# A change to a kernel

A Trainium2 kernel in raw Bass. Each change is traced through the code before it is run; then its result is given, and at the end why.

## The inputs

From the reference program:

~~~python
kernel_name = 'mk_decoder_preln_d1_seqx_r2_f2cef7'
~~~

The reference program's inputs, by name, type and shape:

~~~text
x: float32 [8, 224, 512]
ctx_1024: float32 [8, 750, 512]
mask_1x1xSxS2_fk0: float32 [1, 1, 224, 750]
L0_attn_qkv_w: float32 [1536, 512]
L0_attn_proj_w: float32 [512, 512]
L0_attn_proj_b: float32 [512]
L0_attn_curvature: float32 [1, 4, 1, 1]
L0_xattn_Wq: float32 [512, 512]
L0_xattn_bq: float32 [512]
L0_xattn_Wk: float32 [512, 512]
L0_xattn_bk: float32 [512]
L0_xattn_Wv: float32 [512, 512]
L0_xattn_bv: float32 [512]
L0_xattn_Wo: float32 [512, 512]
L0_xattn_bo: float32 [512]
L0_ffn_w_q: float32 [512, 2048]
L0_ffn_bn_gamma: float32 [2048]
L0_ffn_bn_beta: float32 [2048]
L0_ffn_keys: float32 [8, 128, 2, 128]
L0_ffn_down_embed: float32 [16384, 512]
L0_ffn_up_embed: float32 [16384, 512]
~~~

## The kernel

This version passes the check below. Parts that the changes do not touch are left out, as marked.

~~~python
from contextlib import ExitStack
import concourse.bass as bass
from concourse import mybir
F32 = mybir.dt.float32
U32 = mybir.dt.uint32
ALU = mybir.AluOpType
ACT = mybir.ActivationFunctionType
AX_X = mybir.AxisListType.X
B, S, D = 8, 224, 512
SC = 750
H, HD = 16, 32
N_SDPA, N_HYP, N_COS = 6, 4, 6
N_DOT = N_SDPA + N_COS
HEADS = (*range(N_SDPA), *range(N_SDPA + N_HYP, H), *range(N_SDPA, N_SDPA + N_HYP))
P = 128
KC = D // P
TT = 112
NT = S // TT
CT, NC = 125, SC // 125
HC = SC // 2
HB = 3 * TT
NU = NT * H
HYW = TT + S
LN_EPS = 1e-5
NEG = -3.0e38
SQRT_HD = float(HD) ** 0.5
def spread(ap, axis, n):
    ap = ap.unsqueeze(axis)
    shape = list(ap.shape)
    shape[axis] = n
    return ap.to_broadcast(shape)
class Steps:
    def __init__(self, sem, per):
        self.sem, self.per = sem, per
    def at(self, b, n):
        return b * self.per + n
# ... lines 37 to 42 left out
NQ = NU // 4
TURNS = [0]
for turn_tile, _ in SELF_QUADS:
    TURNS.append(TURNS[-1] + turn_tile + 1)
# ... lines 47 to 66 stand in the diff
            return ctx.enter_context(nc.sbuf_tensor(name, shape, dt))
        def psum(name, shape):
# ... lines 69 to 71 left out
        def steps(name, per):
            return Steps(sem(name), per)
        w_qkv = sb("w_qkv", [P, KC, 3 * D])
# ... lines 75 to 81 left out
        bo = sb("bo", [P, D])
        bq = sb("bq", [P, KC])
# ... lines 84 to 89 left out
        ident = sb("ident", [P, P])
        causal = sb("causal", [TT, S])
        minus_half = sb("minus_half", [TT, NT])
        half = sb("half", [TT, 2 * NT * N_NORM])
# ... lines 94 to 98 left out
        x_in = sb("x_in", [TT, NT, D])
        ctx_t = sb("ctx_t", [P, KC, SC])
        k_t = sb("k_t", [P, KC, SC])
        v_c = sb("v_c", [CT, NC, D])
        x_b = sb("x_b", [TT, NT, D])
        x_n = sb("x_n", [TT, NT, D])
        act_t = sb("act_t", [P, KC, S])
        stats = sb("stats", [TT, NT, 6])
        mean_var = sb("mean_var", [TT, NT, 2])
        var_eps = sb("var_eps", [TT, NT])
        rstd = sb("rstd", [TT, NT])
# ... lines 110 to 115 left out
        q_t = sb("q_t", [P, KC, S])
# ... lines 117 to 129 left out
        row_sums = sb("row_sums", [TT, 2, NU])
        inv_sum = sb("inv_sum", [NU, TT])
        head_rows = sb("head_rows", [NU, NT * KC, P])
        x1 = sb("x1", [TT, NT, D])
        x2 = x1
        ps_s = [psum(f"ps_s{i}", [P, 2, 512]) for i in range(2)]
        bank = [ps_s[0][:, 0, :], ps_s[0][:, 1, :], ps_s[1][:, 0, :], ps_s[1][:, 1, :]]
        ps_t = [psum(f"ps_t{i}", [P, 512]) for i in range(2)]
        ps_o = psum("ps_o", [P, 512])
        ps_y = psum("ps_y", [P, 512])
# ... lines 140 to 147 left out
        w_k_in = sem("w_k_in")
        w_qkv_in = [sem(f"w_qkv_in{part}") for part in range(3)]
# ... lines 150 to 152 left out
        powers_ready = sem("powers_ready")
        x_loaded = steps("x_loaded", 16)
# ... lines 155 to 162 stand in the diff
        in_ready = steps("in_ready", NT)
        act_tr = steps("act_tr", NT)
        act_ready = steps("act_ready", 3 * NT)
        k_done = steps("k_done", 2 * KC)
        k_ready = steps("k_ready", 2 * KC)
        qkv_done = steps("qkv_done", 3 * NT)
        rot_parts = steps("rot_parts", 2 * NT)
        rot_ready = steps("rot_ready", 2 * NT)
        vs_ready = steps("vs_ready", NT)
# ... lines 172 to 177 left out
        q_turned = steps("q_turned", 2 * NT)
# ... lines 179 to 194 left out
        sum_tr = steps("sum_tr", 2)
        inv_ready = steps("inv_ready", 2)
        inv_spread_done = steps("inv_spread_done", 2 * NT)
        proj_done = steps("proj_done", 2 * NT)
        x1_ready = steps("x1_ready", NT)
        x1b_ready = steps("x1b_ready", 1)
        v_done = steps("v_done", NC)
        v_ready = steps("v_ready", NC)
        q2_done = steps("q2_done", KC)
        q2_ready = [steps(f"q2_ready{i}", KC // 2) for i in range(2)]
# ... lines 205 to 209 left out
        cpt_ready = steps("cpt_ready", 2 * NU)
        cpv_done = steps("cpv_done", NQ)
        co_ready = steps("co_ready", NQ)
        x2_ready = steps("x2_ready", NT)
        x2_stored = steps("x2_stored", 16)
        def head_rows_of(h):
# ... lines 216 to 221 stand in the diff
        x2_v = x2_dram.rearrange("(b t p) d -> b p t d", p=TT, t=NT)
# ... lines 223 to 225 left out
        last = B - 1
        block = ctx.enter_context(nc.Block())
        @block.sync
        def _(sp):
            def weight(dst, src, loaded):
                sp.dma_start(dst[:], src.rearrange("(c p) n -> p c n", p=P)).then_inc(loaded, 16)
# ... lines 232 to 256 left out
            sp.wait_ge(x2_stored.sem, 16 * (B + 1))
        @block.tensor
        def _(pe):
            def turn_in(b, t):
                pe.wait_ge(xn_ready.sem, xn_ready.at(b, t + 1))
                out = (ps_y, ps_o)[t]
                for c in range(KC):
# ... lines 264 to 293 stand in the diff
                    pe.wait_ge(k_ready.sem, k_ready.at(b, g))
                out = bank[3] if g == 7 else ps_y
                for kc in range(KC):
                    mm = nc.tensor.matmul(out[:, 0:HC], w_k[:, kc, c * P:(c + 1) * P],
                                          ctx_t[:, kc, part * HC:(part + 1) * HC],
                                          start=(kc == 0), stop=(kc == KC - 1))
                mm.then_inc(k_done.sem, 1)
# ... lines 301 to 326 stand in the diff
                    pe.wait_ge(arg_ready.sem, arg_ready.at(b, N_HYP))
                for c in (KC - 1, KC):
                    for hh in range(N_HYP):
                        rows = head_rows_of(hh)
                        mm = nc.tensor.matmul(bank[hh][0:TT, 0:nk], q_s[rows, c, t * TT:(t + 1) * TT],
                                              keys_t[rows, c, 0:nk], start=(c == KC - 1), stop=(c == KC))
                mm.then_inc(hyp_done.sem, 1)
            def spread_sums(b, k):
# ... lines 335 to 345 stand in the diff
                if kc == KC - 1:
                    mm.then_inc(proj_done.sem, 1)
# ... lines 348 to 354 stand in the diff
                for kc in range(KC):
                    mm = nc.tensor.matmul(ps_y[0:CT, :], ctx_t[:, kc, j * CT:(j + 1) * CT], w_v[:, kc, :],
                                          start=(kc == 0), stop=(kc == KC - 1))
                mm.then_inc(v_done.sem, 1)
            def cross_out(prev, t):
                pe.wait_ge(act_ready.sem, act_ready.at(prev, 2 * NT + t + 1))
# ... lines 361 to 367 stand in the diff
                t, c = SELF_QUADS[s]
                nk = (t + 1) * TT
                if s == 0:
                    pe.wait_ge(arg_ready.sem, arg_ready.at(b, N_HYP * NT))
                else:
                    pe.wait_ge(s_shifted.sem, s_shifted.at(b, 4 * s))
                for i in range(4):
                    rows = head_rows_of(i)
                    mm = nc.tensor.matmul(bank[i][0:TT, 0:nk], q_s[rows, c, t * TT:(t + 1) * TT],
                                          keys_t[rows, c, 0:nk], start=True, stop=True)
                mm.then_inc(s_done.sem, 1)
# ... lines 379 to 410 left out
            def cross_turn(b, u):
                pe.wait_ge(cp_ready.sem, cp_ready.at(b, u + 1))
                for i in range(2):
                    if u >= 1:
                        pe.wait_ge(cpt_ready.sem, cpt_ready.at(b, 2 * u - 1 + i))
                    for j in range(3):
                        o = (3 * i + j) * CT
                        mm = nc.tensor.transpose(ps_t[i][0:CT, j * TT:(j + 1) * TT], ring[:, u % NRING, o:o + CT],
                                                 ident[0:TT, 0:TT])
                    mm.then_inc(cp_tr.sem, 1)
            def cross_weigh(b, q):
# ... lines 422 to 425 left out
                for j in range(NC):
                    if j % 3 == 0:
                        pe.wait_ge(cpt_ready.sem, cpt_ready.at(b, 8 * q + 6 + j // 3 + 1))
                    for i in range(4):
                        h = q // NT * 4 + i
                        mm = nc.tensor.matmul(out_rows(i), v_c[:, j, h * HD:(h + 1) * HD],
                                              prob_t[0:CT, i, j * TT:(j + 1) * TT], start=(j == 0),
                                              stop=(j == NC - 1))
                mm.then_inc(cpv_done.sem, 1)
            def fill(b, s, prev):
# ... lines 436 to 443 stand in the diff
                pe.wait_ge(k_ready.sem, k_ready.at(b, 6))
                if prev is not None:
                    pe.wait_ge(cs_masked.sem, cs_masked.at(prev, NU))
                hyp_scores(b, 0)
                if prev is not None:
# ... lines 449 to 463 stand in the diff
                    if 2 <= s < N_SDOT // 4:
                        self_scores(b, s)
                    fill(b, s, prev)
                    if 1 <= s <= NQ:
# ... lines 468 to 476 stand in the diff
                    for kc in range(KC):
                        project(bank[t], w_proj, t, kc)
                for g in (6, 7):
                    keys_group(b, g)
                for t in range(NT):
                    pe.wait_ge(xn_ready.sem, xn_ready.at(b, NT + t + 1))
                    for c in range(KC):
                        mm = nc.tensor.transpose(ps_t[t][:, c * TT:(c + 1) * TT], x_n[:, t, c * P:(c + 1) * P],
                                                 ident[0:TT, 0:TT])
                    mm.then_inc(act_tr.sem, 1)
                pe.wait_ge(act_ready.sem, act_ready.at(b, 2 * NT))
                pe.wait_ge(k_ready.sem, k_ready.at(b, 2 * KC))
                for c in range(KC):
                    for kc in range(KC):
                        mm = nc.tensor.matmul(bank[c][:, 0:S], w_q[:, kc, c * P:(c + 1) * P], act_t[:, kc, :],
                                              start=(kc == 0), stop=(kc == KC - 1))
                    mm.then_inc(q2_done.sem, 1)
            def cross(b, following):
# ... lines 495 to 499 left out
                for q in range(NQ):
                    if q >= 2:
                        cross_weigh(b, q - 2)
                    for half in range(2):
# ... lines 504 to 509 left out
                        if q >= 1:
                            cross_turn(b, u + 1)
            pe.wait_ge(pool_consts, 2)
            for t in range(NT):
# ... lines 514 to 524 stand in the diff
            middle(0, None)
            with pe.Fori(0, B - 1) as b:
                cross(b, b + 1)
# ... lines 528 to 534 left out
            spread_sums(last, 1)
            for t in range(NT):
                cross_out(last, t)
        @block.vector
# ... lines 539 to 557 stand in the diff
                                      src[:, 0:KC * TT].rearrange("p (c n) -> p c n", c=KC)).then_inc(ready.sem, 1)
            def rotate(b, r):
                t, part = r // 2, r % 2
                dve.wait_ge(qkv_done.sem, qkv_done.at(b, r + 1))
                if r >= 1:
# ... lines 563 to 578 stand in the diff
                                        AX_X, ALU.add).then_inc(sq_used.sem, 1)
            def close_sums(b):
                nc.vector.drain()
                nc.vector.tensor_tensor(sums[:], sums[:], spread(norm_add[:], 1, 2 * NT), ALU.add)\
                    .then_inc(sums_ready.sem, 1)
            def factors(b):
# ... lines 585 to 623 left out
            def values_out(b, j):
                dve.wait_ge(v_done.sem, v_done.at(b, j + 1))
                nc.vector.tensor_tensor(v_c[:, j, :], ps_y[0:CT, :], bv[0:CT, :], ALU.add)\
# ... lines 627 to 633 stand in the diff
                for t in range(NT):
# ... lines 635 to 641 stand in the diff
                    dve.wait_ge(x1b_ready.sem, x1b_ready.at(b, 1))
                dve.wait_ge(proj_done.sem, proj_done.at(b, NT + t + 1))
                nc.vector.tensor_tensor(x2[:, t, :], ps_y[0:TT, :], x_b[:, t, :], ALU.add)\
                    .then_inc(x2_ready.sem, 1)
            def hyp_arg(b, g):
                t, hh = g // N_HYP, g % N_HYP
                nk = (t + 1) * TT
                dve.wait_ge(hyp_done.sem, hyp_done.at(b, t + 1))
                nc.vector.tensor_scalar(hyp_part(arg, t, hh), by_tile(bank[hh][0:TT, 0:nk]),
                                        neg_curv[0:TT, hh:hh + 1], 1.0 + 1e-7, ALU.mult, ALU.max)\
                    .then_inc(arg_ready.sem, 1)
            def shift(b, u):
# ... lines 654 to 663 left out
                nc.vector.tensor_tensor_reduce(by_tile(rows_s[:, u % NSELF, 0:nk]), src,
                                               by_tile(causal_of(t)), -1.0, 3.4e38,
                                               ALU.add, ALU.min, neg_max[:, u:u + 1]).then_inc(s_shifted.sem, 1)
            def turned(b, s):
                t, c = SELF_QUADS[s]
                if s >= 2:
                    dve.wait_ge(pv_done.sem, pv_done.at(b, s - 1))
                for j in range(t + 1):
                    dve.wait_ge(p_tr.sem, p_tr.at(b, TURNS[s] + j + 1))
                    nc.vector.tensor_copy(prob_s[:, s % 2, j], ps_t[j][0:TT, 0:4 * TT]
                                          .rearrange("p (i n) -> p i n", i=4)).then_inc(pt_ready.sem, 1)
            def fill(b, s, prev):
# ... lines 676 to 688 stand in the diff
                if prev is not None:
# ... lines 690 to 729 stand in the diff
                cols = slice(part * HC, (part + 1) * HC)
                dve.wait_ge(cs_done.sem, cs_done.at(b, 2 * q + part + 1))
                if u >= NRING and part == 0:
                    dve.wait_ge(cp_tr.sem, cp_tr.at(b, 2 * (u + 2 - NRING)))
                nc.vector.scalar_tensor_tensor(ring[:, u % NRING:u % NRING + 2, cols], ps_s[pair][0:TT, :, 0:HC],
                                               1.0 / SQRT_HD, spread(mask[:, t, cols], 1, 2), ALU.mult, ALU.mult)\
                    .then_inc(cs_masked.sem, 1)
            def shifted(b, u):
                t = cross_unit(u)[0]
                dve.wait_ge(cs_masked.sem, cs_masked.at(b, u // 4 * 4 + u % 4 // 2 + 3))
                dve.sem_inc(passed_dve, 1)
# ... lines 741 to 764 stand in the diff
            nc.vector.memset(norm_add[:], 0.0)
            dve.wait_ge(tables_in, 16 * 8)
            nc.vector.tensor_scalar(neg_curv[:], curv[:], -1.0, None, ALU.mult)
            nc.vector.reciprocal(inv_curv[:], curv[:])
            nc.vector.drain()
            nc.vector.tensor_copy(norm_add[:, N_COS:], inv_curv[0:TT, :])
# ... lines 771 to 777 stand in the diff
            nc.vector.drain()
# ... lines 779 to 788 stand in the diff
        @block.scalar
        def _(act):
            for dst, src in ((rot_cos, a["rot_cos"].rearrange("(t p) d -> p t d", p=TT)),
# ... lines 792 to 795 left out
                act.dma_start(dst[:], src).then_inc(tables_in, 16)
# ... lines 797 to 801 left out
            def values(b, t):
                act.wait_ge(qkv_done.sem, qkv_done.at(b, 2 * NT + t + 1))
                nc.scalar.copy(v_s[:, t, :], ps_y[0:TT, :]).then_inc(vs_ready.sem, 1)
            def keys_out(b, g):
                act.wait_ge(k_done.sem, k_done.at(b, g + 1))
                c, part = g // 2, g % 2
                src = bank[3] if g == 7 else ps_y
                nc.scalar.activation(k_t[:, c, part * HC:(part + 1) * HC], src[:, 0:HC], ACT.Identity,
                                     bias=bk[:, c:c + 1]).then_inc(k_ready.sem, 1)
# ... lines 811 to 821 left out
            def front(b, q, place):
                if b is None or (q, place) not in FRONT_ACT:
                    return
                stage, part = FRONT_ACT[q, place]
                if stage == "values":
                    values(b, part)
                elif stage == "keys_out":
                    keys_out(b, part)
                else:
                    queries_turned(b, part)
# ... lines 832 to 835 left out
            def cross_quad_out(b, q):
                act.wait_ge(cpv_done.sem, cpv_done.at(b, q + 1))
                nc.scalar.copy(q_t[:, q // NT, q % NT * TT:(q % NT + 1) * TT], ps_o[:, 0:TT]).then_inc(co_ready.sem, 1)
            def middle(b):
                for u in range(NU):
# ... lines 841 to 850 left out
                    nc.scalar.activation(row, row, ACT.Exp,
                                         bias=neg_max[:, u:u + 1], scale=-1.0,
                                         accum_out=row_sums[:, 0, t * H + h:t * H + h + 1]).then_inc(p_ready.sem, 1)
                    if u >= 8 and u % 4 == 3:
                        self_out(b, u // 4 - 2)
                for s in (NQ - 2, NQ - 1):
                    self_out(b, s)
                for g in (6, 7):
                    keys_out(b, g)
                for c in range(0, KC, 2):
                    act.wait_ge(q2_done.sem, q2_done.at(b, c + 1))
                    nc.scalar.activation(q_t[:, c, :], bank[c][:, 0:S], ACT.Identity, bias=bq[:, c:c + 1])\
                        .then_inc(q2_ready[0].sem, 1)
            def cross_exp(b, u):
                t, h = cross_unit(u)
                act.wait_ge(cs_shifted.sem, cs_shifted.at(b, u + 1))
                row = ring[:, u % NRING, :]
                nc.scalar.activation(row, row, ACT.Exp, bias=neg_max[:, u:u + 1], scale=-1.0,
                                     accum_out=row_sums[:, 1, t * H + h:t * H + h + 1]).then_inc(cp_ready.sem, 1)
            def cross_turned(b, u):
                for i in range(2):
                    act.wait_ge(cp_tr.sem, cp_tr.at(b, 2 * u + i + 1))
                    if u >= 4 and u % 4 == 0 and i == 0:
                        act.wait_ge(cpv_done.sem, cpv_done.at(b, u // 4))
# ... lines 875 to 894 stand in the diff
                    front(0, q, place)
            middle(0)
            with act.Fori(0, B - 1) as b:
                cross(b, b + 1)
                middle(b + 1)
            cross(B - 1, None)
        @block.gpsimd
        def _(pool):
            nc.gpsimd.memset(ident[:], 0.0).then_inc(pool_consts, 1)
# ... lines 904 to 907 left out
            def masks():
# ... lines 909 to 911 left out
                nc.gpsimd.affine_select(out=head_rows[:].rearrange("r k (g d) -> r k g d", d=HD),
                                        in_=head_rows[:].rearrange("r k (g d) -> r k g d", d=HD),
                                        compare_op=ALU.not_equal, fill=1.0, base=0,
                                        pattern=[[-4, NT * KC], [-1, 4], [0, HD]], channel_multiplier=1)
# ... lines 916 to 926 stand in the diff
                        .then_inc(rot_ready.sem, 1)
                    pool.wait_ge(rot_ready.sem, rot_ready.at(b, r + 1))
                    heads = qk[:, r, N_SDPA * HD:D]
                    nc.gpsimd.tensor_tensor(squares[:, r % 2, :], heads, heads, ALU.mult).then_inc(sq_ready.sem, 1)
                pool.wait_ge(sums_ready.sem, sums_ready.at(b, 1))
                nc.gpsimd.tensor_tensor(norms[:].rearrange("p r h -> p (r h)"), sums[:].rearrange("p r h -> p (r h)"),
                                        half[:], ALU.pow).then_inc(norms_ready.sem, 1)
            def middle(b, prev):
                pool.wait_ge(arg_ready.sem, arg_ready.at(b, N_HYP * NT))
                pool.sem_inc(passed_pool, 1)
                nc.gpsimd.tensor_scalar(hyp, arg, 1.0, None, ALU.add).then_inc(arg1_ready.sem, 1)
                pool.wait_ge(hyp_root_ready.sem, hyp_root_ready.at(b, 1))
                nc.gpsimd.tensor_tensor(hyp, hyp, arg, ALU.add).then_inc(hyp_sum_ready.sem, 1)
                pool.wait_ge(hyp_ln_ready.sem, hyp_ln_ready.at(b, 1))
                pool.sem_inc(passed_pool, 1)
                for hh in range(N_HYP):
                    part = hyp[:, :, hh * TT:(hh + 1) * TT]
                    last = nc.gpsimd.tensor_scalar(part, part, root_inv_curv[0:TT, hh:hh + 1], 1e-6, ALU.mult, ALU.add)
                last.then_inc(hyp_scaled.sem, 1)
                if prev is not None:
# ... lines 947 to 961 stand in the diff
TOP = 8
NF = 2 * HF
TOK = B * S
NTF = TOK // P
QC = 4
QN = TOK // QC
TPB = 2
NG = -(-NTF // TPB)
RING = 6
HU = TOP // 2
SPT = TOP // HU
NV = NTF * SPT
ND = TOP // HU
# ... lines 975 to 988 left out
        keys = sb("keys", [P, 2, NK])
# ... lines 990 to 992 left out
        mean_var = sb("mean_var", [P, 2])
        var_eps = sb("var_eps", [P, 1])
        std = sb("std", [P, 1])
        rstd = sb("rstd", [P, 1])
        scale = sb("scale", [P, 1])
        shift = sb("shift", [P, 1])
        q_t = sb("q_t", [P, TOK])
# ... lines 1000 to 1002 left out
        row_stats = sb("row_stats", [P, 2, 6])
# ... lines 1004 to 1007 left out
        minus_half = sb("minus_half", [P, 2])
        top = sb("top", [P, NTF, TOP])
        at = sb("at", [P, NTF, TOP], U32)
# ... lines 1011 to 1080 left out
        for half, (p0, m0) in enumerate(((0, 12), (12, 23))):
# ... lines 1082 to 1089 left out
        for k, part in ((32, 0), (33, 1), (34, 2), (35, 3)):
            DVE_STEPS[k].append(("pairs", 0, part))
        for k, part in ((36, 0), (36, 1), (37, 2), (38, 3), (39, 4)):
# ... lines 1093 to 1224 left out
            def steps(head, k):
                for stage, half, part in PE_STEPS.get(k, ()):
                    (project if stage == "project" else match_keys)(head, half, part)
# ... lines 1228 to 1439 left out
            def root(head, half):
                act.wait_ge(bn_var, nth(head, half) + 1)
                nc.scalar.activation(std[:], var_eps[:], ACT.Sqrt).then_inc(bn_std, 1)
# ... lines 1443 to 1453 left out
            def steps(head, k):
                for stage, half, part in ACT_STEPS.get(k, ()):
                    if stage == "root":
                        root(head, half)
                    elif stage == "affine":
                        affine(head, half)
                    else:
                        soften(head)
# ... lines 1462 to 1477 left out
            def turned(n):
                act.wait_ge(xn_turned, n + 1)
                nc.scalar.copy(xn_t[:, :, n * P:(n + 1) * P], ps_out[n % 2][:].rearrange("p (c n) -> p c n", c=KC))\
                    .then_inc(xn_t_ready, 1)
# ... lines 1482 to 1502 left out
        ident = sb("ident_f", [P, P])
# ... lines 1504 to 1510 left out
    qkv = inputs["L0_attn_qkv_w"].reshape(3, D, D)[:, rows, :].reshape(3 * D, D)
    half = HD // 2
# ... lines 1513 to 1540 left out
~~~

## The check

Each version is built for the chip and then run in the instruction-level simulator with its race detector on. The run must end, and the outputs must be finite and agree with the reference within bounds. A version can fail by a data race, a semaphore race, a deadlock, NaN or inf, wrong values, a read of memory that it has not written, or a refusal by the build. The simulator fills memory that was never written with NaN and refuses most reads of bytes that still belong to an earlier tile. The race detector takes semaphore waits and drains, with what follows from them, as order. Queue order serves between TensorE's matmuls and transposes, except in the row-tile case below; on another engine it does not order a compute instruction's write after an earlier compute instruction's read, whatever the distance. It also counts as data races, when nothing orders them, two engines on one PSUM bank and 32-partition quadrant, reads included; two matmuls from different row tiles of one tiling mode into one bank and quadrant; and two Pool instructions in which different Q7 cores both read or both write the same 16 partitions, the cores being counted from each operand's start partition. A wait on an engine's compute instruction covers its earlier compute instructions. Most reads of SBUF or PSUM bytes last written under another tensor's name are refused, padding included.

## Change 1, to the kernel above

~~~diff
--- before.py
+++ after.py
@@ -47,20 +47,21 @@
 QKV_ORDER = (0, 1, 3, 4, 2, 5)
 N_NORM = N_COS + N_HYP
 NRING, NSELF = 6, 12
-ROOT_AT, LN_AT = 4, 9
-RECIP_AT = 14
-FRONT_PE = {(0, 1): ("qkv", 0), (1, 0): ("qkv", 1), (1, 2): ("qkv", 2), (2, 0): ("qkv", 3), (2, 2): ("keys", 0),
-            (3, 0): ("keys", 1), (3, 2): ("qkv", 4), (4, 0): ("qkv", 5), (4, 2): ("keys", 2), (5, 0): ("keys", 3),
-            (5, 2): ("turn_qk", 0), (5, 3): ("turn_qk", 1), (6, 0): ("turn_qk", 2), (6, 1): ("turn_qk", 3),
-            (6, 2): ("turn_qk", 4), (6, 3): ("turn_qk", 5), (7, 0): ("keys", 4), (7, 2): ("keys", 5)}
-FRONT_DVE = {(0, 1): [("rotate", 0)], (1, 0): [("rotate", 1)], (1, 1): [("add_squares", 0), ("rotate", 2)],
-             (2, 0): [("add_squares", 1), ("rotate", 3)], (2, 1): [("add_squares", 2)],
-             (3, 0): [("add_squares", 3), ("close_sums", 0)], (4, 0): [("factors", 0)],
-             (4, 1): [("scale_qk", 0), ("scale_qk", 1)], (5, 0): [("scale_qk", 2), ("scale_qk", 3)],
-             (5, 1): [("keys_turned", 0)], (6, 1): [("keys_turned", 1)]}
-FRONT_ACT = {(2, 2): ("keys_out", 0), (3, 0): ("keys_out", 1), (3, 2): ("values", 0), (4, 0): ("values", 1),
-             (4, 2): ("keys_out", 2), (5, 0): ("keys_out", 3), (5, 2): ("turned", 0), (6, 0): ("turned", 2),
-             (6, 1): ("turned", 3), (6, 3): ("turned", 5), (7, 0): ("keys_out", 4), (7, 2): ("keys_out", 5)}
+ROOT_AT, LN_AT = 0, 4
+RECIP_AT = {10: 0, 14: 1, 18: 2, 22: 4, 26: 3, 30: 5}
+FRONT_PE = {(0, 1): [("qkv_half", 0)], (0, 3): [("qkv_rest", 0), ("qkv", 1)], (1, 1): [("qkv", 2)], (1, 3): [("qkv", 3)],
+            (2, 0): [("qkv", 4)], (3, 0): [("qkv", 5)], (3, 2): [("keys", 0)], (4, 0): [("keys", 1)],
+            (4, 2): [("keys", 2)], (5, 0): [("keys", 3)], (5, 1): [("turn_qk", 0)], (5, 2): [("turn_qk", 1)],
+            (5, 3): [("turn_qk", 2)], (6, 0): [("keys", 4)], (6, 1): [("turn_qk", 3)], (6, 2): [("turn_qk", 4)],
+            (6, 3): [("turn_qk", 5)], (7, 3): [("keys", 5)]}
+FRONT_DVE = {(1, 0): [("rotate", 0)], (1, 3): [("rotate", 1)], (1, 4): [("add_squares", 0)], (2, 0): [("rotate", 2)],
+             (2, 3): [("add_squares", 1), ("rotate", 3)], (2, 4): [("add_squares", 2)],
+             (3, 3): [("add_squares", 3), ("close_sums", 0)], (4, 3): [("factors", 0)],
+             (4, 4): [("scale_qk", 0), ("scale_qk", 1)], (5, 3): [("scale_qk", 2), ("scale_qk", 3)],
+             (5, 4): [("keys_turned", 0)], (6, 4): [("keys_turned", 1)]}
+FRONT_ACT = {(2, 0): ("values", 0), (3, 0): ("values", 1), (3, 2): ("keys_out", 0), (4, 0): ("keys_out", 1),
+             (4, 2): ("keys_out", 2), (5, 0): ("keys_out", 3), (5, 1): ("turned", 0), (5, 3): ("turned", 2),
+             (6, 0): ("keys_out", 4), (6, 1): ("turned", 3), (6, 3): ("turned", 5), (7, 3): ("keys_out", 5)}
 def build_attention(nc, a, x2_dram):
     with ExitStack() as ctx:
         def sb(name, shape, dt=F32):
@@ -155,8 +156,8 @@
         ctx_loaded = steps("ctx_loaded", 16)
         consts = sem("consts")
         pool_consts = sem("pool_consts")
-        var_ready = steps("var_ready", 2)
-        rstd_ready = steps("rstd_ready", 2)
+        var_ready = steps("var_ready", 1 + NT)
+        rstd_ready = steps("rstd_ready", 1 + NT)
         xn_ready = steps("xn_ready", 2 * NT)
         xb_ready = steps("xb_ready", 1)
         in_tr = steps("in_tr", NT)
@@ -216,6 +217,10 @@
             return slice(HD * (h % 4), HD * (h % 4 + 1))
         def out_rows(i):
             return ps_o[HD * i:HD * (i + 1), 0:TT]
+        def sums_out(k):
+            return (bank[0], ps_t[0])[k]
+        def spread_out(k, t):
+            return ((bank[2], bank[3]), ps_t)[k][t]
         def cross_unit(u):
             return u // 4 % NT, u // (4 * NT) * 4 + u % 4
         x_v = a["x"].rearrange("b (t p) d -> b p t d", p=TT)
@@ -264,30 +269,32 @@
                     mm = nc.tensor.transpose(out[:, c * TT:(c + 1) * TT], x_n[:, t, c * P:(c + 1) * P],
                                              ident[0:TT, 0:TT])
                 mm.then_inc(in_tr.sem, 1)
-            def qkv(b, n):
+            def front_bank(n):
+                return ps_o if n == 1 else ps_y
+            def qkv(b, n, part=None):
                 j = QKV_ORDER[n]
-                t, part = j // 3, j % 3
-                pe.wait_ge(in_ready.sem, in_ready.at(b, t + 1))
-                if n in (1, 2, 3):
-                    pe.wait_ge(rot_parts.sem, rot_parts.at(b, n))
-                elif n == 4:
-                    pe.wait_ge(k_ready.sem, k_ready.at(b, 2))
-                elif n == 5:
-                    pe.wait_ge(vs_ready.sem, vs_ready.at(b, 1))
-                for kc in range(KC):
-                    mm = nc.tensor.matmul(ps_y[0:TT, :], act_t[:, kc, t * TT:(t + 1) * TT],
-                                          w_qkv[:, kc, part * D:(part + 1) * D],
+                t, third = j // 3, j % 3
+                if part != 1:
+                    pe.wait_ge(in_ready.sem, in_ready.at(b, NT if n == 1 else t + 1))
+                    if n == 2:
+                        pe.wait_ge(rot_parts.sem, rot_parts.at(b, 1))
+                    elif n in (3, 4):
+                        pe.wait_ge(rot_parts.sem, rot_parts.at(b, n))
+                    elif n == 5:
+                        pe.wait_ge(vs_ready.sem, vs_ready.at(b, 1))
+                for kc in {None: range(KC), 0: range(KC // 2), 1: range(KC // 2, KC)}[part]:
+                    mm = nc.tensor.matmul(front_bank(n)[0:TT, :], act_t[:, kc, t * TT:(t + 1) * TT],
+                                          w_qkv[:, kc, third * D:(third + 1) * D],
                                           start=(kc == 0), stop=(kc == KC - 1))
-                mm.then_inc(qkv_done.sem, 1)
+                if part != 0:
+                    mm.then_inc(qkv_done.sem, 1)
             def keys_group(b, g):
                 c, part = g // 2, g % 2
                 if g == 0:
                     pe.wait_ge(ctx_loaded.sem, ctx_loaded.at(b, 16))
-                    pe.wait_ge(rot_parts.sem, rot_parts.at(b, 4))
-                elif g == 2:
                     pe.wait_ge(vs_ready.sem, vs_ready.at(b, 2))
-                elif g == 4:
-                    pe.wait_ge(q_turned.sem, q_turned.at(b, 2 * NT))
+                elif g in (4, 5):
+                    pe.wait_ge(q_turned.sem, q_turned.at(b, 2 * (g - 3)))
                 elif g == 6:
                     pe.wait_ge(v_ready.sem, v_ready.at(b, NC))
                 elif g < 6:
@@ -301,26 +308,30 @@
             def turn_qk(b, g):
                 t, r = g // 3, g % 3
                 pe.wait_ge(qk_scaled.sem, qk_scaled.at(b, 2 * t + min(r, 1) + 1))
-                if g == 0:
-                    pe.wait_ge(k_ready.sem, k_ready.at(b, 4))
-                elif r == 2:
+                if r == 0:
+                    pe.wait_ge(k_ready.sem, k_ready.at(b, 4 + t))
+                elif r == 1:
+                    pe.wait_ge(q_turned.sem, q_turned.at(b, 2 * t + 1))
+                else:
                     pe.wait_ge(k_turned.sem, k_turned.at(b, t + 1))
-                else:
-                    pe.wait_ge(q_turned.sem, q_turned.at(b, {1: 1, 3: 2, 4: 3}[g]))
                 for c in range(KC if r < 2 else 2):
                     src = qk[:, 2 * t + r, c * P:(c + 1) * P] if r < 2 else qk[:, 2 * t + c, D:D + P]
                     mm = nc.tensor.transpose(ps_y[:, c * TT:(c + 1) * TT], src, ident[0:TT, 0:TT])
                 mm.then_inc(qk_tr.sem, 1)
             def front(b, q, place):
-                if b is None or (q, place) not in FRONT_PE:
+                if b is None:
                     return
-                stage, part = FRONT_PE[q, place]
-                if stage == "qkv":
-                    qkv(b, part)
-                elif stage == "keys":
-                    keys_group(b, part)
-                else:
-                    turn_qk(b, part)
+                for stage, part in FRONT_PE.get((q, place), ()):
+                    if stage == "qkv":
+                        qkv(b, part)
+                    elif stage == "qkv_half":
+                        qkv(b, part, 0)
+                    elif stage == "qkv_rest":
+                        qkv(b, part, 1)
+                    elif stage == "keys":
+                        keys_group(b, part)
+                    else:
+                        turn_qk(b, part)
             def hyp_scores(b, t):
                 nk = (t + 1) * TT
                 if t == 1:
@@ -335,11 +346,11 @@
                 pe.wait_ge(inv_ready.sem, inv_ready.at(b, k + 1))
                 for t in range(NT):
                     for c in range(KC):
-                        mm = nc.tensor.matmul(ps_t[t][:, c * TT:(c + 1) * TT], head_rows[:, t * KC + c, :], inv_sum[:],
+                        mm = nc.tensor.matmul(spread_out(k, t)[:, c * TT:(c + 1) * TT], head_rows[:, t * KC + c, :], inv_sum[:],
                                               start=True, stop=True)
                     mm.then_inc(inv_spread_done.sem, 1)
             def turn_sums(k):
-                nc.tensor.transpose(ps_t[0][0:NU, 0:TT], row_sums[:, k, :], ident[0:TT, 0:TT]).then_inc(sum_tr.sem, 1)
+                nc.tensor.transpose(sums_out(k)[0:NU, 0:TT], row_sums[:, k, :], ident[0:TT, 0:TT]).then_inc(sum_tr.sem, 1)
             def project(out, w, t, kc):
                 mm = nc.tensor.matmul(out[0:TT, :], act_t[:, kc, t * TT:(t + 1) * TT], w[:, kc, :],
                                       start=(kc == 0), stop=(kc == KC - 1))
@@ -348,7 +359,7 @@
             def values_group(b, j, prev):
                 if j == 0:
                     pe.wait_ge(k_ready.sem, k_ready.at(b, 6))
-                elif j == 1 and prev is not None:
+                elif j == 2 and prev is not None:
                     pe.wait_ge(x2_ready.sem, x2_ready.at(prev, NT))
                 else:
                     pe.wait_ge(v_ready.sem, v_ready.at(b, j))
@@ -361,7 +372,7 @@
                 if t == 1:
                     pe.wait_ge(x2_ready.sem, x2_ready.at(prev, 1))
                 elif prev is not last:
-                    pe.wait_ge(v_ready.sem, v_ready.at(prev + 1, 1))
+                    pe.wait_ge(v_ready.sem, v_ready.at(prev + 1, 2))
                 for kc in range(KC):
                     project(ps_y, w_o, t, kc)
             def self_scores(b, s):
@@ -436,8 +447,8 @@
                 if s in (1, 2):
                     if prev is not None:
                         cross_out(prev, s - 1)
-                elif s < NQ:
-                    values_group(b, max(s - 2, 0), prev)
+                elif 3 <= s < NC + 1:
+                    values_group(b, s - 1, prev)
             def middle(b, prev):
                 pe.wait_ge(q_turned.sem, q_turned.at(b, 2 * NT))
                 pe.wait_ge(k_turned.sem, k_turned.at(b, NT))
@@ -449,15 +460,17 @@
                     cross_weigh(prev, NQ - 2)
                 hyp_scores(b, 1)
                 if prev is not None:
-                    cross_turn(prev, NU - 4)
+                    for u in (NU - 4, NU - 3):
+                        cross_turn(prev, u)
                 self_scores(b, 0)
+                values_group(b, 0, prev)
                 if prev is not None:
-                    for u in range(NU - 3, NU):
+                    for u in (NU - 2, NU - 1):
                         cross_turn(prev, u)
                     cross_weigh(prev, NQ - 1)
                     turn_sums(1)
                 self_scores(b, 1)
-                fill(b, 0, prev)
+                values_group(b, 1, prev)
                 if prev is not None:
                     spread_sums(prev, 1)
                 for s in range(1, NQ + 2):
@@ -468,9 +481,10 @@
                         if s == 1 and prev is not None:
                             pe.wait_ge(act_ready.sem, act_ready.at(prev, 3 * NT))
                         self_turn(b, s - 1)
+                    if s == NQ:
+                        turn_sums(0)
                     if s >= 2:
                         self_weigh(b, s - 2, prev)
-                turn_sums(0)
                 spread_sums(b, 0)
                 for t in range(NT):
                     pe.wait_ge(act_ready.sem, act_ready.at(b, t + 1))
@@ -514,11 +528,11 @@
                 turn_in(0, t)
             for q in range(NQ):
                 for place in range(4):
-                    stage, part = FRONT_PE.get((q, place), ("", 0))
-                    if stage == "qkv":
-                        pe.wait_ge(w_qkv_in[QKV_ORDER[part] % 3], 16)
-                    elif stage == "keys" and part == 0:
-                        pe.wait_ge(w_k_in, 16)
+                    for stage, part in FRONT_PE.get((q, place), ()):
+                        if stage in ("qkv", "qkv_half"):
+                            pe.wait_ge(w_qkv_in[QKV_ORDER[part] % 3], 16)
+                        elif stage == "keys" and part == 0:
+                            pe.wait_ge(w_k_in, 16)
                     front(0, q, place)
             pe.wait_ge(pool_consts, 4)
             pe.wait_ge(weights_in, 16 * 4)
@@ -539,19 +553,19 @@
         def _(dve):
             nc.vector.memset(minus_half[:], -0.5)
             nc.vector.memset(half[:], 0.5).then_inc(powers_ready, 1)
-            def norm(b, src, k):
-                for t in range(NT):
+            def row_stats(b, src, tiles):
+                for t in tiles:
                     nc.vector.bn_stats(stats[:, t, :], src[:, t, :])
                 nc.vector.drain()
-                for t in range(NT):
+                for t in tiles:
                     nc.vector.bn_aggr(mean_var[:, t, :], stats[:, t, :])
                 nc.vector.drain()
-                nc.vector.tensor_scalar(var_eps[:], mean_var[:, :, 1], LN_EPS, None, ALU.add)\
+                cols = slice(tiles[0], tiles[-1] + 1)
+                nc.vector.tensor_scalar(var_eps[:, cols], mean_var[:, cols, 1], LN_EPS, None, ALU.add)\
                     .then_inc(var_ready.sem, 1)
-                dve.wait_ge(rstd_ready.sem, rstd_ready.at(b, k + 1))
-                for t in range(NT):
-                    nc.vector.tensor_scalar(x_n[:, t, :], src[:, t, :], mean_var[:, t, 0:1], rstd[:, t:t + 1],
-                                            ALU.subtract, ALU.mult).then_inc(xn_ready.sem, 1)
+            def normed(src, t):
+                nc.vector.tensor_scalar(x_n[:, t, :], src[:, t, :], mean_var[:, t, 0:1], rstd[:, t:t + 1],
+                                        ALU.subtract, ALU.mult).then_inc(xn_ready.sem, 1)
             def act_out(b, t, src, turned, ready):
                 dve.wait_ge(turned.sem, turned.at(b, t + 1))
                 nc.vector.tensor_copy(act_t[:, :, t * TT:(t + 1) * TT],
@@ -563,16 +577,17 @@
                     dve.wait_ge(rot_ready.sem, rot_ready.at(b, r))
                 if r >= 2:
                     dve.wait_ge(sq_used.sem, sq_used.at(b, r - 1))
-                src = ps_y[0:TT, :].rearrange("p (h s d) -> p h s d", h=H, s=2)
+                out = (ps_o if r == 1 else ps_y)[0:TT, :]
+                src = out.rearrange("p (h s d) -> p h s d", h=H, s=2)
                 parts = rot_b.rearrange("p (h s d) -> p h s d", h=H, s=2)
                 nc.vector.tensor_tensor(rot_a[:, r % 2, :].rearrange("p (h d) -> p h d", h=H),
-                                        ps_y[0:TT, :].rearrange("p (h d) -> p h d", h=H),
+                                        out.rearrange("p (h d) -> p h d", h=H),
                                         spread(rot_cos[:, t, :], 1, H), ALU.mult)
                 for s in range(2):
-                    last = nc.vector.tensor_tensor(parts[:, :, s, :], src[:, :, 1 - s, :],
+                    done = nc.vector.tensor_tensor(parts[:, :, s, :], src[:, :, 1 - s, :],
                                                    spread(rot_sin[:, t, s * HD // 2:(s + 1) * HD // 2], 1, H),
                                                    ALU.mult)
-                last.then_inc(rot_parts.sem, 1)
+                done.then_inc(rot_parts.sem, 1)
             def add_squares(b, r):
                 dve.wait_ge(sq_ready.sem, sq_ready.at(b, r + 1))
                 nc.vector.tensor_reduce(sums[:, r, :], squares[:, r % 2, :].rearrange("p (h d) -> p h d", d=HD),
@@ -627,7 +642,7 @@
                     .then_inc(v_ready.sem, 1)
             def inverses(b, k):
                 dve.wait_ge(sum_tr.sem, sum_tr.at(b, k + 1))
-                nc.vector.reciprocal(inv_sum[:], ps_t[0][0:NU, 0:TT]).then_inc(inv_ready.sem, 1)
+                nc.vector.reciprocal(inv_sum[:], sums_out(k)[0:NU, 0:TT]).then_inc(inv_ready.sem, 1)
             def outputs(b, k):
                 done, heads = ((so_ready, q_s), (co_ready, q_t))[k]
                 dve.wait_ge(done.sem, done.at(b, NQ))
@@ -635,7 +650,8 @@
                     cols = slice(t * TT, (t + 1) * TT)
                     dve.wait_ge(inv_spread_done.sem, inv_spread_done.at(b, NT * k + t + 1))
                     nc.vector.tensor_tensor(act_t[:, :, cols], heads[:, 0:KC, cols],
-                                            ps_t[t][:, 0:KC * TT].rearrange("p (c n) -> p c n", c=KC), ALU.mult)\
+                                            spread_out(k, t)[:, 0:KC * TT].rearrange("p (c n) -> p c n", c=KC),
+                                            ALU.mult)\
                         .then_inc(act_ready.sem, 1)
             def residual_2(b, t):
                 if t == 0:
@@ -676,13 +692,23 @@
                 if s in (1, 2):
                     if prev is not None:
                         residual_2(prev, s - 1)
-                elif s < NQ:
-                    values_out(b, max(s - 2, 0))
+                elif 3 <= s < NC + 1:
+                    values_out(b, s - 1)
             def middle(b, prev):
-                for g in range(N_HYP * NT):
+                if prev is not None:
+                    shifted(prev, NU - 4)
+                for g in range(N_HYP):
                     hyp_arg(b, g)
+                if prev is not None:
+                    shifted(prev, NU - 3)
+                for g in range(N_HYP, N_HYP * NT):
+                    hyp_arg(b, g)
+                if prev is not None:
+                    for u in (NU - 2, NU - 1):
+                        shifted(prev, u)
                 for u in range(4):
                     shift(b, u)
+                values_out(b, 0)
                 dve.wait_ge(arg1_ready.sem, arg1_ready.at(b, 1))
                 nc.vector.scalar_tensor_tensor(hyp, arg, -1.0, hyp, ALU.add, ALU.mult)\
                     .then_inc(hyp_sq_ready.sem, 1)
@@ -690,40 +716,41 @@
                     inverses(prev, 1)
                 for u in range(4, 8):
                     shift(b, u)
+                values_out(b, 1)
                 if prev is not None:
                     outputs(prev, 1)
-                fill(b, 0, prev)
                 for s in range(1, NQ + 1):
                     for u in range(max(4 * s, 8), min(4 * s + 4, NU)):
-                        if RECIP_AT <= u < RECIP_AT + 6:
-                            i = u - RECIP_AT
+                        if u in RECIP_AT:
+                            i = RECIP_AT[u]
                             if i == 0:
                                 dve.wait_ge(hyp_scaled.sem, hyp_scaled.at(b, 1))
                             part = hyp[:, i // 2, (i % 2) * 2 * TT:(i % 2 + 1) * 2 * TT]
                             nc.vector.reciprocal(part, part)
-                            if i % 2 == 1:
-                                nc.vector.drain()
+                            nc.vector.drain()
                         shift(b, u)
                     fill(b, s, prev)
-                    if s >= 1:
-                        turned(b, s - 1)
+                    turned(b, s - 1)
                 inverses(b, 0)
                 outputs(b, 0)
+            def tail(b):
                 dve.wait_ge(xb_ready.sem, xb_ready.at(b, 1))
                 dve.wait_ge(x2_stored.sem, x2_stored.at(b, 16))
                 for t in range(NT):
                     dve.wait_ge(proj_done.sem, proj_done.at(b, t + 1))
                     nc.vector.tensor_tensor(x1[:, t, :], bank[t][0:TT, :], x_b[:, t, :], ALU.add)\
                         .then_inc(x1_ready.sem, 1)
-                nc.vector.drain()
-                norm(b, x1, 1)
+                    nc.vector.drain()
+                    row_stats(b, x1, (t,))
+                for t in range(NT):
+                    dve.wait_ge(rstd_ready.sem, rstd_ready.at(b, 2 + t))
+                    normed(x1, t)
                 for t in range(NT):
                     act_out(b, t, ps_t[t], act_tr, act_ready)
-            def queries_out(b):
-                for c in range(1, KC, 2):
-                    dve.wait_ge(q2_done.sem, q2_done.at(b, c + 1))
-                    nc.vector.tensor_scalar(q_t[:, c, :], bank[c][:, 0:S], bq[:, c:c + 1], None, ALU.add)\
-                        .then_inc(q2_ready[1].sem, 1)
+            def queries_out(b, c):
+                dve.wait_ge(q2_done.sem, q2_done.at(b, c + 1))
+                nc.vector.tensor_scalar(q_t[:, c, :], bank[c][:, 0:S], bq[:, c:c + 1], None, ALU.add)\
+                    .then_inc(q2_ready[1].sem, 1)
             def masked(b, q, part, pair):
                 t = q % NT
                 u = 4 * q + 2 * pair
@@ -741,24 +768,33 @@
                 row = ring[:, u % NRING, :]
                 nc.vector.tensor_tensor_reduce(row, row, mask_bias[:, t, :], -1.0, 3.4e38,
                                                ALU.add, ALU.min, neg_max[:, u:u + 1]).then_inc(cs_shifted.sem, 1)
+            def front_norm(b):
+                dve.wait_ge(rstd_ready.sem, rstd_ready.at(b, 1))
+                for t in range(NT):
+                    normed(x_in, t)
             def cross(b, following):
                 if following is not None:
                     dve.wait_ge(x_loaded.sem, x_loaded.at(following, 16))
-                    norm(following, x_in, 0)
-                queries_out(b)
+                    row_stats(following, x_in, range(NT))
+                queries_out(b, 1)
+                if following is not None:
+                    front_norm(following)
+                queries_out(b, 3)
                 if following is not None:
                     inputs_in(following)
-                for q in range(NQ + 1):
-                    if q >= 1:
-                        for u in range(4 * q - 4, 4 * q):
-                            shifted(b, u)
-                    if q < NQ:
-                        for half in range(2):
-                            front(following, q, half)
-                            masked(b, q, half, 0)
-                            masked(b, q, half, 1)
+                for q in range(NQ):
+                    for place in range(4):
+                        if q >= 1:
+                            shifted(b, 4 * q - 4 + place)
+                        front(following, q, place)
+                    masked(b, q, 0, 0)
+                    masked(b, q, 0, 1)
+                    front(following, q, 4)
+                    masked(b, q, 1, 0)
+                    masked(b, q, 1, 1)
             dve.wait_ge(x_loaded.sem, 16)
-            norm(0, x_in, 0)
+            row_stats(0, x_in, range(NT))
+            front_norm(0)
             inputs_in(0)
             nc.vector.memset(factor[:], 1.0)
             nc.vector.memset(qk[:], 0.0)
@@ -771,7 +807,7 @@
             nc.vector.memset(factor[:, 0:2 * NT:2, 0:N_SDPA], 1.0 / SQRT_HD)
             nc.vector.drain().then_inc(consts, 1)
             for q in range(NQ):
-                for place in range(2):
+                for place in range(5):
                     front(0, q, place)
             dve.wait_ge(mask_in, 16)
             nc.vector.tensor_scalar(mask_bias[:], mask[:], -1.0, 1.0, ALU.mult, ALU.add)
@@ -779,10 +815,14 @@
             nc.vector.tensor_scalar(mask_bias[:], mask_bias[:], -1.0e10, None, ALU.mult)
             middle(0, None)
             with dve.Fori(0, B - 1) as b:
+                tail(b)
                 cross(b, b + 1)
                 middle(b + 1, b)
-            cross(B - 1, None)
-            inverses(B - 1, 1)
+            tail(last)
+            cross(last, None)
+            for u in range(NU - 4, NU):
+                shifted(last, u)
+            inverses(last, 1)
             outputs(B - 1, 1)
             for t in range(NT):
                 residual_2(B - 1, t)
@@ -875,20 +915,25 @@
                     nc.scalar.copy(prob_t[0:CT, u % 4, i * HB:(i + 1) * HB], ps_t[i][0:CT, 0:HB])\
                         .then_inc(cpt_ready.sem, 1)
             def cross(b, following):
-                for q in range(NQ + 1):
+                for q in range(NQ):
                     if q >= 1:
                         for u in range(4 * q - 4, 4 * q):
                             cross_exp(b, u)
                     if q >= 2:
                         cross_quad_out(b, q - 2)
-                    for half in range(2):
-                        u = 4 * q - 4 + 2 * half
-                        front(following, q, 2 * half)
-                        if q >= 1:
-                            cross_turned(b, u)
-                        front(following, q, 2 * half + 1)
-                        if q >= 1:
-                            cross_turned(b, u + 1)
+                    for place in range(4):
+                        if q >= 1 and place in (0, 2):
+                            cross_turned(b, 4 * q - 4 + place)
+                        front(following, q, place)
+                        if q >= 1 and place in (1, 3):
+                            cross_turned(b, 4 * q - 4 + place)
+                for u in (NU - 4, NU - 2):
+                    cross_exp(b, u)
+                    cross_exp(b, u + 1)
+                    if u == NU - 4:
+                        cross_quad_out(b, NQ - 2)
+                    cross_turned(b, u)
+                    cross_turned(b, u + 1)
                 cross_quad_out(b, NQ - 1)
             for q in range(NQ):
                 for place in range(4):
@@ -916,11 +961,16 @@
                 nc.gpsimd.affine_select(out=causal[:], in_=causal[:], compare_op=ALU.is_ge, fill=NEG, base=TT,
                                         pattern=[[-1, S]], channel_multiplier=1).then_inc(pool_consts, 1)
                 pool.wait_ge(consts, 2)
-            def root(b, k):
-                pool.wait_ge(var_ready.sem, var_ready.at(b, k + 1))
-                nc.gpsimd.tensor_tensor(rstd[:], var_eps[:], minus_half[:], ALU.pow).then_inc(rstd_ready.sem, 1)
+            def root(b, n, cols):
+                pool.wait_ge(var_ready.sem, var_ready.at(b, n + 1))
+                nc.gpsimd.tensor_tensor(rstd[:, cols], var_eps[:, cols], minus_half[:, cols], ALU.pow)\
+                    .then_inc(rstd_ready.sem, 1)
+            def with_bias(b):
+                pool.wait_ge(x1_ready.sem, x1_ready.at(b, NT))
+                nc.gpsimd.tensor_tensor(x_b[:], x1[:], spread(bo[0:TT, :], 1, NT), ALU.add)\
+                    .then_inc(x1b_ready.sem, 1)
             def front(b):
-                root(b, 0)
+                root(b, 0, slice(0, NT))
                 for r in range(2 * NT):
                     pool.wait_ge(rot_parts.sem, rot_parts.at(b, r + 1))
                     nc.gpsimd.tensor_tensor(qk[:, r, 0:D], rot_a[:, r % 2, :], rot_b, ALU.add)\
@@ -947,15 +997,16 @@
                     pool.wait_ge(x2_ready.sem, x2_ready.at(prev, NT))
                 nc.gpsimd.tensor_tensor(x_b[:], x_in[:], spread(proj_b[0:TT, :], 1, NT), ALU.add)\
                     .then_inc(xb_ready.sem, 1)
-                root(b, 1)
-                nc.gpsimd.tensor_tensor(x_b[:], x1[:], spread(bo[0:TT, :], 1, NT), ALU.add)\
-                    .then_inc(x1b_ready.sem, 1)
+                for t in range(NT):
+                    root(b, 1 + t, slice(t, t + 1))
             front(0)
             masks()
             middle(0, None)
             with pool.Fori(0, B - 1) as b:
                 front(b + 1)
+                with_bias(b)
                 middle(b + 1, b)
+            with_bias(last)
 HF = 8
 KD = 128
 NK = 128
~~~

### Trace

1. The diff, in order.
- Tables: ROOT_AT 0, LN_AT 4, RECIP_AT a dict; FRONT_PE, FRONT_DVE and FRONT_ACT rescheduled, DVE with five places.
- var_ready and rstd_ready go to 3 steps per batch.
- New helpers sums_out (bank[0] or ps_t[0]) and spread_out (bank[2], bank[3] or ps_t).
- PE qkv may be split by kc; group n=1 goes to ps_o; waits change. keys_group and turn_qk waits change.
- turn_sums and spread_sums use the helpers. The values_group and cross_out waits on ps_y change; fill runs values 2..5.
- PE middle: cross turns 28..31 redistributed; values 0 and 1 called directly; turn_sums(0) moves to s=8.
- DVE: norm becomes row_stats plus normed; rotate reads ps_o for r=1; inverses and outputs use the helpers; middle takes over the last four shifted calls and values_out 0 and 1; tail is split off; cross is reordered.
- ACT: cross tail reordered. Pool: root by column, with_bias moved behind front(b+1).

2. RECIP_AT. hyp has three blocks. Indices 0 and 1 (u=10, 14) are block 0; 2 and 4 (u=18, 22) are blocks 1 and 2 for heads 0-1; 3 and 5 (u=26, 30) the same for heads 2-3. If quad 6 is tile 0 and quad 7 tile 1, u=28 needs 2 and 4, and u=30 needs 3 and 5, each issued before with a drain. SELF_QUADS is left out, so that order is unconfirmed.

3. Norm. Does Pool's rstd meet the right step? Front uses var_ready at 1 and rstd_ready at 1; tail produces var 2 and 3, Pool answers with `root(b, 1 + t, slice(t, t + 1))`, and DVE waits `rstd_ready.at(b, 2 + t)`. Three steps each match the constant. Writing var_eps column 1 beside Pool's read of column 0 touches other bytes. stats and mean_var are rewritten only after drains. `tail` reads x1 after `nc.vector.drain()`.

4. with_bias. x_b is overwritten after `x1_ready.at(b, NT)`, and the DVE adds that read x_b carry that increment. residual_2 waits x1b_ready before it writes x2, which is x1. The next x_b write in Pool middle follows x2_ready NT. This is ordered.

5. ps_o in the front. `qkv` n=1 writes ps_o after in_ready NT, so the turned t=1 copy is out. Rotate 1 reads it at DVE (1,3). cross_weigh(b,0) writes ps_o at q=2, after PE's qkv 3 at (1,3), whose wait is rot_parts 3; rotate 2 follows rotate 1 on DVE, so the read is covered. n=2 into ps_y needs only rot_parts 1, since ps_y held r=0.

6. Front deadlock? PE (1,3) waits rot_parts 3, which DVE gives at (2,0), after masked(1,1,*), which needs cs_done 4. The PE lines that place the cross scores (504 to 509) are left out; the wait closes if scores of a half come before its odd place. PE (2,0) waits rot_parts 4, given at DVE (2,3), whose rotate 3 needs qkv_done 4 from (1,3). PE (5,3) waits k_turned 1 from DVE (5,4), needing masked(5,0,1) and so turn 17, issued in half 0. PE (5,1) waits k_ready 4 from ACT (5,0), placed after turned(16), which PE issued earlier. keys 4 waits q_turned 2 from ACT (5,1) and (5,3). keys 5 waits q_turned 4 from (6,3). No cycle among printed lines.

7. k_t: keys_out 2 at (4,2) overwrites chunk 1; that chunk's cross quads are 2 and 3, issued earlier on PE. keys 4 at (6,0) comes after quads 4 and 5. k_done covers those earlier PE reads.

8. Self sums. turn_sums(0) at s=8 writes bank[0] after self_turn(b,7), the turn of the last quad's exponentials; bank[0]'s last reader was an earlier shift. spread_sums(b,0) uses bank[2] and bank[3]; keys_group 7 reuses bank[3] after project waits act_ready 2, which follows outputs' read of it.

9. ps_y in middle. values 0 waits k_ready 6, values 1 waits v_ready 1, cross_out t=0 waits v_ready 2, t=1 waits x2_ready 1, values 2 waits x2_ready NT. Fill with 3 <= s < 7 runs 2..5, so six groups = NC. The PSUM side is in order.

10. Where do the values land? `values_out(b, j)` writes `v_c[:, j, :]`, and v_c is one buffer, `sb("v_c", [CT, NC, D])`. Its readers are in cross_weigh: `nc.tensor.matmul(out_rows(i), v_c[:, j, h * HD:(h + 1) * HD], ...)` for every j from 0 to 5. Take middle(1, 0). The new PE order is: cross_weigh(0, 6), hyp_scores(1, 1), cross_turn 28 and 29, self_scores(1, 0), **values_group(1, 0)**, cross_turn 30 and 31, **cross_weigh(0, 7)**, turn_sums(1), self_scores(1, 1), values_group(1, 1). Before the change, values_group(1, 0) came from `fill(b, 0, prev)`, after cross_weigh(0, 7). That PE order made v_done also cover the last read of v_c.

11. Does another line hold DVE back? DVE runs hyp_arg, shifted 28..31, shift 0..3, then `values_out(b, 0)`, whose only wait is `dve.wait_ge(v_done.sem, v_done.at(b, j + 1))`, here v_done(1, 1). That is raised by values_group(1, 0), issued before cross_weigh(0, 7), so it says nothing about that read. shift 0..3 wait on self scores 0, also earlier on PE. No cpv_done wait appears in values_out or between it and the start of DVE middle.

12. Does the opposite order exist, write before read? cross_weigh(0, 7) prints `cpt_ready.at(b, 8 * q + 6 + j // 3 + 1)`, that is 63 and 64, from ACT's cross_turned(31). ACT waits before it, in cross_exp(31), on cs_shifted 32, which DVE raises in shifted(31), before values_out. Nothing in that chain waits on v_ready(1, 1). Lines 422 to 425 are left out; even a wait there on v_ready would only make the read take batch 1's values for head outputs of batch 0. So `v_c[:, 0, :]`, 125 partitions by 512 columns, is written by DVE for batch 1 while PE still has to read heads 12 to 15 of it for batch 0's last cross quad. The Trainium skill's overview says the engines run in parallel and only semaphores order them.

13. values_out(1, 1) is different: values_group(1, 1) follows cross_weigh(0, 7) on PE, and v_done 2 covers the read. Only j=0 is exposed, in every iteration with a previous batch; middle(0, None) is free of it.

14. Weighing: the hidden SELF_QUADS order and score placement leave small doubts, but the v_c overlap is visible in printed lines and unordered on every schedule. It would also give wrong numbers if DVE wins, yet the detector should name the access pair first. Forecast: a data race on v_c between DVE's values_out(b, 0) and PE's cross_weigh(prev, 7).

Verdict before the run: it fails with a data race (chance of passing: 4 in 100).

### Result

The version failed with a data race.

~~~text
RaceCondition: Single-core race (core 0)
READ(v_c) without proper synchronization with prior op WRITE(v_c) which is DVE instruction #312, but this READ is only synchronized with DVE instructions through #303.
Prior Instruction I-3132 : DVE TensorTensor wait:S[v_done]>=R[DVE_tmp_2787] out=[dt.float32@v_c_set:[[3072, 125], [1, 512]]] in=[dt.float32@ps_y_set:[[512, 125], [1, 512]], dt.float32@bv_set:[[512, 125], [1, 512]]] op=AluOpType.add  update:S[v_ready]++1
Current Instruction I-1457 :  PE Matmult wait:S[cpt_ready]>=R[PE_tmp_1454] out=[dt.float32@ps_o_set:[[512, 32], [1, 112]]] in=[dt.float32@prob_t_set:[[2688, 125], [1, 112]], dt.float32@v_c_set+384:[[3072, 125], [1, 32]]] start_tensor_calc=True stop_tensor_calc=False tile_size=(128, 32) tile_position=(0, 0) 
~~~

## Trying a fix

Steps 10 to 12 found this. DVE #312, waiting on `v_done` and raising `v_ready`, is `values_out(b, 0)`; the PE read at `v_c_set+384` is head 12, j = 0, of `cross_weigh(prev, NQ - 1)`, ordered only through DVE #303. The write needs `cpv_done` of that quad; a DVE wait keeps the early `values_group(b, 0, prev)`.

~~~diff
--- before.py
+++ after.py
@@ -709,4 +709,6 @@
                 for u in range(4):
                     shift(b, u)
+                if prev is not None:
+                    dve.wait_ge(cpv_done.sem, cpv_done.at(prev, NQ))
                 values_out(b, 0)
                 dve.wait_ge(arg1_ready.sem, arg1_ready.at(b, 1))
~~~

`cpv_done.at(prev, NQ)` is raised by the last matmul of `cross_weigh(prev, NQ - 1)`, so the write follows every read of `v_c`; `v_done` 2 already covers `values_out(b, 1)`. No cycle shows: that weighing needs ACT's units up to 31, whose `shifted` calls precede the wait on DVE. What remains is a fault in left-out lines that the first race hid, such as the order in `SELF_QUADS`. A pass is likely. Chance of passing: 82 in 100.

The patched version passed the check.

The pass confirms that the missing order before `values_out(b, 0)` was the fault, and that the wait closes no cycle; the patched version was not run on a chip. The patch cures it and keeps PE's early group, but DVE gives up overlapping that write with quad 7's weighing. Issuing `values_group(b, 0, prev)` after that weighing on PE is another place. The forecast's "every read of `v_c`" holds for the previous batch's reads; the current batch's come later.

## Why change 1 failed

The rule, from the check, is that a read and a write of the same bytes on two engines need a semaphore path between them. In the passing kernel `fill(b, 0, prev)` issued group 0 after `cross_weigh(prev, NQ - 1)`, so `v_done` also vouched for the last read of `v_c`.

A chip could be harmed: the Trainium skill's overview calls unsynchronised access between engines a real hazard, and where DVE's write lands first, batch b's values would enter the previous batch's output (not run).

The trace in hindsight. Steps 10 to 12 decided it and hold: the new PE order, the lone `v_done` wait, and the search for the opposite path.

Steps 2, 6, 11 and 12 leaned on left-out lines: the order of SELF_QUADS, the placement of the cross scores, the start of `shift`, and the start of `cross_weigh`. The message settles the last two: the write came before the read, so no wait in `shift` held it back for that weighing, and the read is synchronised with DVE only through #303. The pass settles the other two as far as the check reaches, since the patched version adds only one guarded wait to DVE and leaves that order and that placement as they were. The wrong numbers of step 14 were never seen in a run.

To carry over. When a refill of a single-buffered operand is moved earlier on the producing engine, check that its completion semaphore is still raised after the previous round's last read of that buffer, or that the writer is ordered after that read by another wait, because the writer on the other engine may wait for nothing else.
